# A change to a kernel

A Trainium2 kernel in Tile for eight cores. Each change is traced through the code before it is run; then its result is given, and at the end why.

## The inputs

From the reference program:

~~~python
kernel_name = 'mk_adj_preln_d4_adj_r2_3ce88e'
~~~

The reference program's inputs, by name, type and shape, before any split over the cores:

~~~text
x: bfloat16 [32, 256, 128]
adj: bfloat16 [256, 256]
L0_gnn_q: bfloat16 [128, 128]
L0_gnn_k: bfloat16 [128, 128]
L0_gnn_v: bfloat16 [128, 128]
L1_gnn_weight_1: bfloat16 [128, 128, 7]
L2_gnn_others_weight: bfloat16 [128, 128]
L2_gnn_self_weight: bfloat16 [128, 128]
L2_gnn_att_weight: bfloat16 [256, 1]
L3_gnn_W: bfloat16 [2, 128, 128]
L3_gnn_e: bfloat16 [1, 128]
L3_gnn_bias: bfloat16 [128]
~~~

## The kernel

This version passes the check below.

~~~python
from concourse import bass, mybir
F32 = mybir.dt.float32
BF = mybir.dt.bfloat16
ACTF = mybir.ActivationFunctionType
ALU = mybir.AluOpType
AX = mybir.AxisListType
ENG = mybir.EngineType
NEG = -9000000000000000.0
NB = 4
BIAS = {"V": 0.3, "G": 0.0}
KEEP_WARM = 0.7
EPS = 1e-5
LNEXP = "natural_log_exp_and_others"
EXPTANH = "exp_and_others"
def input_shard_spec():
    return {"x": (("core_a", "core_b", "hbm"), None, None)}
class Strand:
    def __init__(self, gen, prio, t):
        self.gen, self.prio, self.last = gen, prio, t
        self.ready, self.eng = t, None
        self.req = None
class Order:
    def __init__(self, banks, loads, filler):
        self.filler = filler
        self.bank_at = {b: 0.0 for b in banks}
        self.done = dict(loads)
        self.free = {}
        self.columns, self.rates = {}, {}
        self.strands = []
    def tensor_time(self, cost, t):
        k = int((t + 3.55) / 3.413)
        if k not in self.rates:
            full = self.columns.get(k - 1, 0) >= 3060
            self.rates[k] = (2.0 if self.rates.get(k - 1, 1.2) > 1.2 else 2.4) if full else 1.2
        self.columns[k] = self.columns.get(k, 0) + 2000 * cost
        return 2.0 * cost / self.rates[k]
    def add(self, gen, prio, t=0.0):
        s = Strand(gen, prio, t)
        self.strands.append(s)
        self.step(s, None)
    def step(self, s, value):
        while True:
            try:
                s.req = s.gen.send(value)
            except StopIteration:
                self.strands.remove(s)
                return
            value = None
            if s.req[0] == "free":
                for b in s.req[1]:
                    self.bank_at[b] = s.last
            elif s.req[0] == "freeat":
                self.add(self.free_after(*s.req[1:]), 0, s.last)
            elif s.req[0] == "wait":
                s.req = ("op", (("none", 0.0),), s.req[1], None, True)
                return
            elif s.req[0] == "spawn":
                self.add(s.req[1], s.req[2], s.last)
            else:
                return
    def free_after(self, banks, deps):
        yield ("op", (("none", 0.0),), deps, None, True)
        yield ("free", banks)
    def start(self, s):
        r = s.req
        if r[0] == "banks":
            if len(self.bank_at) < r[1]:
                return None
            return max(s.last, sorted(self.bank_at.values())[r[1] - 1])
        _, ways, deps, name, chained = r
        t = (s.ready if ways[0][0] == s.eng == "P" else s.last) if chained else 0.0
        for d in deps:
            if d not in self.done:
                return None
            t = max(t, self.done[d])
        s.way = min(ways, key=lambda w: max(t, self.free.get(w[0], 0.0)) + w[1] + BIAS.get(w[0], 0.0))
        return max(t, self.free.get(s.way[0], 0.0))
    def run(self):
        while self.strands:
            best = None
            for s in self.strands:
                t = self.start(s)
                if t is not None and (best is None or (t, s.prio) < best[:2]):
                    best = (t, s.prio, s)
            assert best is not None, [s.req for s in self.strands]
            t, _, s = best
            if s.req[0] == "banks":
                got = sorted(self.bank_at, key=self.bank_at.get)[:s.req[1]]
                for b in got:
                    del self.bank_at[b]
                s.last = max(s.last, t)
                self.step(s, got)
                continue
            _, _, deps, name, chained = s.req
            eng, cost = s.way
            if eng == "none":
                s.last = t
                self.step(s, eng)
                continue
            if eng == "P":
                at = self.free.get("P", 0.5)
                until = at + (t - at) * KEEP_WARM - 0.1
                idle = [b for b, freed in self.bank_at.items() if freed <= at]
                while idle and at < until:
                    self.filler(idle[0])
                    at += self.tensor_time(0.128, at)
                cost = self.tensor_time(cost, max(t, at))
            if not (eng == s.eng == "P"):
                s.ready = s.last
            s.eng = eng
            self.free[eng] = t + cost
            end = t + cost + (0.2 if eng == "P" else 0.14)
            s.last = max(s.last, end)
            if name is not None:
                self.done[name] = end
            self.step(s, eng)
def op(eng, cost, deps=(), name=None, chained=True):
    return ("op", ((eng, cost),), deps, name, chained)
def alt(ways, deps=(), name=None, chained=True):
    return ("op", ways, deps, name, chained)
def kernel(tc, ins, outs):
    nc = tc.nc
    V, S, G, T = nc.vector, nc.scalar, nc.gpsimd, nc.tensor
    with (
        tc.tile_pool(name="const", bufs=1) as cp,
        tc.tile_pool(name="psum", bufs=1, space=bass.MemoryType.PSUM) as pp,
    ):
        def cst(shape, dt, name):
            return cp.tile(shape, dt, name=name)
        own = [pp.tile([128, 512], F32, name=f"own{b}") for b in range(NB)]
        banks = [pp.tile([128, 512], F32, name=f"bank{i}") for i in range(4)]
        def flipped(b):
            return own[b][:, 0:128].bitcast(BF)
        x0 = cst([128, NB, 2, 128], BF, "x0")
        adj = cst([128, 2, 256], BF, "adj")
        qk = cst([128, 2, 128], BF, "qk")
        vw = cst([128, 128], BF, "vw")
        w1r = cst([128, 128, 7], BF, "w1r")
        wos = cst([128, 2, 128], BF, "wos")
        att = cst([128, 2], BF, "att")
        w3 = cst([128, 2, 128], BF, "w3")
        ecol = cst([128, 1], BF, "ecol")
        elast = cst([128, 1], BF, "elast")
        bias2 = cst([1, 2, 128], BF, "bias2")
        for u in range(2):
            nc.sync.dma_start(out=x0[:, 2 * u:2 * u + 2],
                              in_=ins["x"][2 * u:2 * u + 2].rearrange("b (p t) c -> p b t c", t=2))
        nc.scalar.dma_start(out=qk[:, 0], in_=ins["L0_gnn_q"][:, :])
        nc.scalar.dma_start(out=qk[:, 1], in_=ins["L0_gnn_k"][:, :])
        nc.sync.dma_start(out=adj[:], in_=ins["adj"].rearrange("(p t) j -> p t j", t=2))
        nc.scalar.dma_start(out=vw[:], in_=ins["L0_gnn_v"][:, :])
        nc.sync.dma_start(out=w1r[:], in_=ins["L1_gnn_weight_1"][:, :, :])
        nc.sync.dma_start(out=wos[:, 0], in_=ins["L2_gnn_others_weight"][:, :])
        nc.sync.dma_start(out=wos[:, 1], in_=ins["L2_gnn_self_weight"][:, :])
        nc.sync.dma_start(out=att[:], in_=ins["L2_gnn_att_weight"].rearrange("(t f) o -> f (t o)", t=2))
        nc.sync.dma_start(out=w3[:], in_=ins["L3_gnn_W"].rearrange("g c o -> c g o"))
        nc.sync.dma_start(out=ecol[:], in_=ins["L3_gnn_e"].rearrange("o r -> r o"))
        nc.sync.dma_start(out=elast[:], in_=ins["L3_gnn_e"][0:1, 127:128].broadcast_to([128, 1]))
        for t in range(2):
            nc.sync.dma_start(out=bias2[:, t], in_=ins["L3_gnn_bias"].rearrange("(o c) -> o c", o=1))
        loads = dict(x0=2.5, x1=3.5, qk=3.6, adj=4.2, vw=4.2, w1r=5.2, wos=5.6, att=6.2, w3=6.5, ecol=7.0)
        warm = cst([128, 256], BF, "warm")
        identf = cst([128, 128], F32, "identf")
        ident = cst([128, 128], BF, "ident")
        epst = cst([128, 1], F32, "epst")
        mhalf = cst([128, 2], F32, "mhalf")
        onesb = cst([128, 128], BF, "onesb")
        AT = cst([128, 2, 256], BF, "AT")
        A2T = cst([128, 2, 256], BF, "A2T")
        A3T = cst([128, 2, 256], BF, "A3T")
        adjv = adj[:].rearrange("p t (j s) -> p t s j", s=2)
        mqk = cst([128, 128], BF, "mqk")
        vx = cst([128, 129], BF, "vx")
        wc = cst([128, 4, 129], BF, "wc")
        wx = cst([128, 2, 129], BF, "wx")
        wu = cst([128, 2, 2], BF, "wu")
        mk = cst([128, 512], BF, "mk")
        halves = cst([128, 2], BF, "halves")
        cx = cst([128, 129], BF, "cx")
        perm = cst([128, 2, 128], F32, "perm")
        mb = cst([128, 2, 2, 64], F32, "mb")
        m2 = cst([128, 2, 2, 64], BF, "m2")
        ntb = cst([128, 2], F32, "ntb")
        cnt = cst([128, 2], F32, "cnt")
        A4T = cst([128, 2, 256], BF, "A4T")
        dg = cst([128, 2, 128], BF, "dg")
        hv = [cst([128, 2, 130], BF, f"hv{b}") for b in range(NB)]
        xc = [cst([128, 2, 130], BF, f"xc{b}") for b in range(NB)]
        mv = [cst([128, 2, 2], F32, f"mv{b}") for b in range(NB)]
        every = [cst([128, 8, 256], BF, f"every{b}") for b in range(NB)]
        yo = [cst([128, 2, 128], BF, f"yo{b}") for b in range(NB)]
        x4 = [[cst([128, 2, 130], BF, f"x{l}_{b}") for b in range(NB)] for l in range(4)]
        def flat(t):
            return t.rearrange("p a b -> p (a b)")
        def wide(s, n):
            return s.unsqueeze(2).broadcast_to([128, 2, n])
        def copy(e, out, in_):
            (S.copy if e == "A" else V.tensor_copy)(out, in_)
        def scale(e, out, in_, by):
            if e == "A":
                S.activation(out, in_, ACTF.Copy, scale=by)
            else:
                (V if e == "V" else G).tensor_scalar(out, in_, by, None, op0=ALU.mult)
        def tt(e, out, a, b, f):
            (V if e == "V" else G).tensor_tensor(out, a, b, op=f)
        def ts(e, *args, **kw):
            (V if e == "V" else G).tensor_scalar(*args, **kw)
        def psum_copy(n, deps=(), name=None, chained=True):
            return alt((("A", 0.051 + n / 1200), ("V", 0.065 + n / 960)), deps, name, chained)
        def first():
            yield op("V", 0.1)
            V.memset(warm[:], 0.0)
            yield op("V", 0.01)
            V.memset(epst[:], EPS)
            yield op("V", 0.01)
            V.memset(mhalf[:], -0.5)
            yield op("V", 0.15, name="ones")
            V.memset(onesb[:], 1.0)
            yield op("G", 0.5)
            G.memset(identf[:], 1.0)
            yield op("G", 0.24)
            G.affine_select(out=identf[:], in_=identf[:], pattern=[[-1, 128]], compare_op=ALU.is_equal,
                            fill=0.0, base=0, channel_multiplier=1)
            yield op("G", 0.23, name="ident")
            G.tensor_copy(ident[:], identf[:])
            yield op("V", 0.01)
            V.memset(halves[:], 0.0)
            yield op("V", 0.01)
            V.memset(halves[0:64, 0:1], 1.0)
            yield op("V", 0.01, name="halves")
            V.memset(halves[64:128, 1:2], 1.0)
            for b in range(NB):
                yield op("G", 0.03, name=("hvone", b))
                G.memset(hv[b][:, :, 129:130], 1.0)
        def setup_qk():
            yield op("A", 1.3, name="tab0")
            S.preload_act_table_set(EXPTANH)
            (k,) = yield ("banks", 1)
            p = banks[k][:].bitcast(BF)
            yield op("P", 0.06, ("qk", "ident"))
            T.transpose(p[:, 0:128], qk[:, 0], ident[:])
            yield op("P", 0.06)
            T.transpose(p[:, 128:256], qk[:, 1], ident[:])
            qkT = cst([128, 2, 128], BF, "qkT")
            e = yield psum_copy(256)
            copy(e, flat(qkT[:]), p[:, :256])
            m = banks[k][:, 256:384]
            yield op("P", 0.06)
            T.matmul(m, lhsT=qkT[:, 0], rhs=qkT[:, 1], start=True, stop=True)
            e = yield psum_copy(128, name="mqk")
            copy(e, mqk[:], m)
            yield ("free", [k])
        def transpose4(dst, blocks, deps, name):
            (k,) = yield ("banks", 1)
            p = banks[k][:].bitcast(BF)
            for tj in range(2):
                for ti in range(2):
                    yield op("P", 0.06, deps)
                    T.transpose(p[:, (tj * 2 + ti) * 128:(tj * 2 + ti + 1) * 128], blocks[:, ti, tj], ident[:])
            e = yield psum_copy(512, name=name)
            copy(e, flat(dst[:]), p[:, 0:512])
            yield ("free", [k])
        def centering():
            yield op("V", 0.2, ("ident",))
            V.tensor_scalar(cx[:, 0:128], identf[:], 1.0 / 128, None, op0=ALU.subtract)
            yield op("V", 0.06, name="cx")
            V.memset(cx[:, 128:129], 1.0 / 128)
        def bf_copy(n, deps=(), name=None):
            return alt((("A", 0.051 + n / 1200), ("V", 0.065 + n / 1920)), deps, name)
        def setup_v():
            (k,) = yield ("banks", 1)
            p = banks[k][:].bitcast(BF)
            yield op("P", 0.06, ("vw", "ident"))
            T.transpose(p[:, 0:128], vw[:], ident[:])
            vT = cst([128, 128], BF, "vT")
            e = yield bf_copy(128)
            copy(e, vT[:], p[:, 0:128])
            m = banks[k][:, 256:385]
            yield op("P", 0.06, ("cx",))
            T.matmul(m, lhsT=vT[:], rhs=cx[:], start=True, stop=True)
            e = yield psum_copy(129, name="vx")
            copy(e, vx[:], m)
            yield ("free", [k])
        def setup_powers():
            for dst, src, need, name in ((A2T, AT, ("AT",), "A2T"), (A3T, A2T, (), "A3T")):
                (k,) = yield ("banks", 1)
                m = banks[k][:]
                for tj in range(2):
                    for tk in range(2):
                        yield op("P", 0.12, need)
                        T.matmul(m[:, tj * 256:(tj + 1) * 256], lhsT=adjv[:, tk, tj], rhs=src[:, tk],
                                 start=(tk == 0), stop=(tk == 1))
                e = yield psum_copy(512, name=name)
                copy(e, flat(dst[:]), m)
                yield ("free", [k])
        def setup_w1():
            (k,) = yield ("banks", 1)
            p = banks[k][:].bitcast(BF)
            w1v = w1r[:].rearrange("c o k -> c k o")
            for n in range(7):
                yield op("P", 0.06, ("w1r", "ident"))
                T.transpose(p[:, n * 128:(n + 1) * 128], w1v[:, n], ident[:])
            w1T = cst([128, 7, 128], BF, "w1T")
            e = yield bf_copy(896)
            copy(e, flat(w1T[:]), p[:, 0:896])
            yield ("free", [k])
            for half in range(2):
                (k,) = yield ("banks", 1)
                m = banks[k][:, 0:258]
                for n in range(2):
                    w = (1 + 2 * half + n) % 4
                    parts = (w, w + 3) if w else (0,)
                    for part in parts:
                        yield op("P", 0.06, ("cx",))
                        T.matmul(m[:, n * 129:(n + 1) * 129], lhsT=w1T[:, part], rhs=cx[:],
                                 start=(part == parts[0]), stop=(part == parts[-1]))
                e = yield psum_copy(258, name="wc")
                copy(e, flat(wc[:, 2 * half:2 * half + 2]), m)
                yield ("free", [k])
        def setup_w2():
            (k,) = yield ("banks", 1)
            p = banks[k][:].bitcast(BF)
            for n in range(2):
                yield op("P", 0.06, ("wos", "ident"))
                T.transpose(p[:, n * 128:(n + 1) * 128], wos[:, n], ident[:])
            woT = cst([128, 2, 128], BF, "woT")
            e = yield bf_copy(256)
            copy(e, flat(woT[:]), p[:, 0:256])
            m = banks[k][:, 256:258]
            yield op("P", 0.03, ("att",))
            T.matmul(m, lhsT=woT[:, 0], rhs=att[:], start=True, stop=True)
            def columns():
                (j,) = yield ("banks", 1)
                mm = banks[j][:, 0:258]
                for n in range(2):
                    yield op("P", 0.06, ("cx",))
                    T.matmul(mm[:, n * 129:(n + 1) * 129], lhsT=woT[:, n], rhs=cx[:], start=True, stop=True)
                e = yield psum_copy(258, name="wx")
                copy(e, flat(wx[:]), mm)
                yield ("free", [j])
            yield ("spawn", columns(), 4.5)
            ua = cst([128, 2], F32, "ua")
            yield op("V", 0.07)
            V.tensor_copy(ua[:], m)
            yield ("free", [k])
            yield op("V", 0.07)
            V.tensor_copy(wu[:, :, 1], ua[:])
            yield op("V", 0.07, name="wu")
            V.tensor_tensor(wu[:, :, 0], ua[:, 0:1].broadcast_to([128, 2]), ua[:, 1:2].broadcast_to([128, 2]), op=ALU.add)
        def setup_perm():
            yield op("G", 0.24)
            G.memset(perm[:], 0.0)
            for base in (0, -128):
                yield op("G", 0.35, name="perm")
                G.affine_select(out=perm[:], in_=perm[:], pattern=[[1, 2], [2, 128]], compare_op=ALU.not_equal,
                                fill=1.0, base=base, channel_multiplier=-1)
        def setup_masks():
            ATv = AT[:].rearrange("p k (t i) -> p k t i", t=2)
            yield op("G", 0.82, ("AT",), "mb")
            G.tensor_scalar(mb[:], ATv[:, :, :, 0:64], 0.0, NEG, op0=ALU.is_le, op1=ALU.mult)
            (k,) = yield ("banks", 1)
            mkv = mk[:].rearrange("p (t j s) -> p t s j", t=2, s=2)
            num = banks[k][:, 0:4].rearrange("p (k h) -> p k h", k=2)
            for tk in range(2):
                for t in range(2):
                    yield op("P", 0.02, ("mk", "halves"))
                    T.matmul(num[:, tk], lhsT=mkv[:, t, tk], rhs=halves[:], start=(t == 0), stop=(t == 1))
            nu = cst([128, 2, 2], F32, "nu")
            yield op("V", 0.07)
            V.tensor_copy(nu[:], num)
            yield ("free", [k])
            allz = cst([128, 2], F32, "allz")
            yield op("V", 0.07)
            V.tensor_scalar(ntb[:], nu[:, :, 1], 0.0, -NEG, op0=ALU.is_le, op1=ALU.mult)
            yield op("V", 0.07, chained=False)
            V.tensor_tensor(allz[:], nu[:, :, 0], nu[:, :, 1], op=ALU.add)
            yield op("V", 0.07)
            V.tensor_scalar(allz[:], allz[:], 0.0, None, op0=ALU.is_le)
            yield op("V", 0.07, name="masks")
            V.scalar_tensor_tensor(cnt[:], allz[:], 128.0, nu[:, :, 1], op0=ALU.mult, op1=ALU.add)
            for k in range(2):
                yield op("G", 0.6, name="m2", chained=(k == 0))
                G.tensor_scalar(m2[:, k], ATv[:, k, :, 64:128], 0.0, allz[:, k:k + 1], op0=ALU.is_gt, op1=ALU.max)
        def setup_l3():
            tri = cst([128, 128], F32, "tri")
            yield op("G", 0.14)
            G.memset(tri[:], 1.0)
            yield op("G", 0.24)
            G.affine_select(out=tri[:], in_=tri[:], pattern=[[1, 128]], compare_op=ALU.is_gt,
                            fill=0.0, base=0, channel_multiplier=-1)
            iof = cst([128, 128], F32, "iof")
            yield op("G", 0.18)
            G.iota(iof[:], pattern=[[1, 128]], base=0, channel_multiplier=0, allow_small_or_imprecise_dtypes=True)
            iop = cst([128, 1], F32, "iop")
            yield op("G", 0.08)
            G.iota(iop[:], pattern=[[0, 1]], base=-255, channel_multiplier=1, allow_small_or_imprecise_dtypes=True)
            onesr = cst([128, 512], BF, "onesr")
            yield op("G", 0.46)
            G.memset(onesr[:], 1.0)
            yield op("V", 0.2, ("adj",), "mk")
            V.tensor_scalar(mk[:], flat(adj[:]), 0.0, None, op0=ALU.is_gt)
            mbn = cst([128, 512], F32, "mbn")
            def side():
                e = yield alt((("G", 1.88), ("V", 0.4)), name="mbn")
                ts(e, mbn[:], mk[:], 1.0, -NEG, op0=ALU.subtract, op1=ALU.mult)
            yield ("spawn", side(), 50)
            cum = cst([128, 512], F32, "cum")
            yield op("V", 1.12)
            V.tensor_tensor_scan(cum[:], onesr[:], mk[:], 0.0, op0=ALU.mult, op1=ALU.add)
            (k,) = yield ("banks", 1)
            off = banks[k][:, 0:1]
            yield op("P", 0.06)
            T.matmul(off, lhsT=tri[:], rhs=cum[:, 511:512], start=True, stop=True)
            offs = cst([128, 3], F32, "offs")
            yield op("V", 0.07)
            V.tensor_copy(offs[:, 0:1], off)
            yield ("free", [k])
            yield op("V", 0.07)
            V.tensor_tensor(offs[:, 1:2], offs[:, 0:1], cum[:, 511:512], op=ALU.add)
            yield op("V", 0.07, name="offs")
            V.tensor_scalar(offs[:, 2:3], offs[:, 0:1], -256.0, None, op0=ALU.add)
            oh = cst([128, 128], BF, "oh")
            oh2 = cst([128, 128], BF, "oh2")
            def side2():
                e = yield alt((("G", 0.57), ("V", 0.26)))
                ts(e, oh[:], iof[:], offs[:, 0:1], None, op0=ALU.is_ge)
                e = yield alt((("G", 0.57), ("V", 0.26)))
                ts(e, oh2[:], iof[:], offs[:, 1:2], None, op0=ALU.is_lt)
                e = yield alt((("G", 0.38), ("V", 0.14)), name="oh")
                tt(e, oh[:], oh[:], oh2[:], ALU.mult)
            yield ("spawn", side2(), 45)
            rk = cst([128, 512], BF, "rk")
            yield op("V", 0.4)
            V.tensor_scalar(rk[:], cum[:], offs[:, 2:3], 0.0, op0=ALU.add, op1=ALU.min)
            e = yield alt((("V", 0.34), ("G", 1.1)))
            tt(e, rk[:], rk[:], mk[:], ALU.mult)
            aw = cst([128, 512], F32, "aw")
            def side3():
                e = yield alt((("G", 1.9), ("V", 0.4)), ("ecol",))
                ts(e, aw[:], rk[:], -128.0, elast[:], op0=ALU.is_ge, op1=ALU.mult)
                e = yield alt((("G", 1.22), ("V", 0.6)), ("mbn",), "aw")
                tt(e, aw[:], aw[:], mbn[:], ALU.add)
            yield ("spawn", side3(), 46)
            em = cst([128, 1], F32, "em")
            yield op("V", 0.13)
            V.tensor_scalar(em[:], iop[:], -128.0, ecol[:], op0=ALU.is_lt, op1=ALU.mult)
            yield ("wait", ("oh",))
            (k,) = yield ("banks", 1)
            p = banks[k][:].bitcast(BF)
            yield op("P", 0.06)
            T.transpose(p[:, :128], oh[:], ident[:])
            ohT = cst([128, 128], BF, "ohT")
            yield op("V", 0.19)
            V.tensor_scalar(ohT[:], p[:, :128], em[:], None, op0=ALU.mult)
            yield ("free", [k])
            (k,) = yield ("banks", 1)
            gg = banks[k][:]
            yield op("P", 0.25, ("oh",))
            T.matmul(gg, lhsT=oh[:], rhs=rk[:], start=True, stop=True)
            sel = cst([128, 512], BF, "sel")
            yield op("V", 0.66)
            V.tensor_scalar(sel[:], gg, iop[:], None, op0=ALU.is_equal)
            yield ("free", [k])
            (k,) = yield ("banks", 1)
            vv = banks[k][:]
            yield op("P", 0.25)
            T.matmul(vv, lhsT=ohT[:], rhs=sel[:], start=True, stop=True)
            av = cst([128, 512], F32, "av")
            rm = cst([128, 2], F32, "rm")
            for t in range(2):
                yield op("V", 0.35, ("aw",))
                V.tensor_tensor_reduce(av[:, t * 256:(t + 1) * 256], vv[:, t * 256:(t + 1) * 256],
                                       aw[:, t * 256:(t + 1) * 256], scale=1.0, scalar=-3.0e38,
                                       op0=ALU.add, op1=ALU.max, accum_out=rm[:, t:t + 1])
            yield ("free", [k])
            yield op("V", 0.07)
            V.tensor_scalar(rm[:], rm[:], -1.0, None, op0=ALU.mult)
            rz = cst([128, 2], F32, "rz")
            ae = cst([128, 514], BF, "ae")
            for t in range(2):
                yield op("A", 0.5, chained=(t == 0))
                S.activation(ae[:, t * 256:(t + 1) * 256], av[:, t * 256:(t + 1) * 256], ACTF.Exp,
                             bias=rm[:, t:t + 1], accum_out=rz[:, t:t + 1])
            yield op("V", 0.08)
            V.reciprocal(rz[:], rz[:])
            for t in range(2):
                e = yield alt((("V", 0.2), ("A", 0.4)), chained=(t == 0))
                scale(e, ae[:, t * 256:(t + 1) * 256], ae[:, t * 256:(t + 1) * 256], rz[:, t:t + 1])
            diag = ae[:].rearrange("p (t x) -> p t x", t=2)[:, :, 0:256].rearrange("p t (j s) -> p t j s", s=2)[:, :, :, 0]
            e = yield alt((("V", 0.34), ("G", 0.62)), name="dg")
            tt(e, dg[:], diag, ident[:].unsqueeze(1).broadcast_to([128, 2, 128]), ALU.mult)
            e = yield alt((("V", 0.34), ("G", 0.62)))
            tt(e, diag, diag, dg[:], ALU.subtract)
            yield from transpose4(A4T, ae[:, 0:512].rearrange("p (t j s) -> p t s j", t=2, s=2), (), "A4T")
        def relu(e, out, in_):
            if e == "A":
                S.activation(out, in_, ACTF.Relu)
            else:
                V.tensor_scalar(out, in_, 0.0, None, op0=ALU.max)
        sc0 = 1.0 / (8.0 * 128.0 ** 0.5)
        tanhs = tuple(("tanh", b) for b in range(NB))
        def tables():
            yield op("A", 1.3, tanhs, "tab2")
            S.preload_act_table_set(LNEXP)
        rstd = {(l, b): cst([128, 2], F32, f"rs{l}_{b}") for l in range(1, 4) for b in range(NB)}
        rs_0 = {}
        def stats(b):
            sb_ = cst([128, 2, 6], F32, f"sb{b}")
            for t in range(2):
                yield op("V", 0.2, (f"x{b // 2}",), chained=(t == 0))
                V.bn_stats(sb_[:, t], x0[:, b, t])
            for t in range(2):
                yield op("V", 0.08, name=("mv", b), chained=(t == 0))
                V.bn_aggr(mv[b][:, t], sb_[:, t])
            yield ("spawn", residual0(b), b + 20)
            ve = cst([128, 2], F32, f"ve{b}")
            yield op("V", 0.07)
            V.tensor_scalar(ve[:], mv[b][:, :, 1], EPS, None, op0=ALU.add)
            rs_0[b] = cst([128, 2], F32, f"rs0_{b}")
            yield op("G", 0.67)
            G.tensor_tensor(rs_0[b][:], ve[:], mhalf[:], op=ALU.pow)
            yield ("spawn", layer0(b), b - 8)
        def residual0(b):
            yield op("G", 0.13)
            G.tensor_copy(xc[b][:, :, 128], mv[b][:, :, 0])
            for t in range(2):
                e = yield alt((("G", 0.57), ("V", 0.17)), name=("xc", b), chained=(t == 0))
                ts(e, xc[b][:, t, 0:128], x0[:, b, t], mv[b][:, t, 0:1], None, op0=ALU.subtract)
        def layer0(b):
            rs = rs_0[b]
            z = cst([128, 2, 128], BF, f"z{b}")
            hp = flipped(b)
            for t in range(2):
                yield op("V", 0.22, chained=(t == 0))
                V.tensor_scalar(z[:, t], x0[:, b, t], mv[b][:, t, 0:1], rs[:, t:t + 1],
                                op0=ALU.subtract, op1=ALU.mult)
            for t in range(2):
                yield op("P", 0.06, ("ident",))
                T.transpose(hp[:, t * 128:(t + 1) * 128], z[:, t], ident[:])
            hT = cst([128, 2, 128], BF, f"hT0_{b}")
            e = yield alt((("A", 0.26), ("V", 0.2)))
            relu(e, flat(hT[:]), hp)
            gp = own[b][:, 256:512]
            yield op("P", 0.12, ("mqk",))
            T.matmul(gp, lhsT=mqk[:], rhs=flat(hT[:]), start=True, stop=True)
            def values():
                (k,) = yield ("banks", 1)
                hvv = banks[k][:, 0:258].rearrange("p (t c) -> p t c", t=2)
                for t in range(2):
                    yield op("P", 0.06, ("vx",))
                    T.matmul(hvv[:, t], lhsT=hT[:, t], rhs=vx[:], start=True, stop=True)
                e = yield psum_copy(258, (("hvone", b),), ("hv", b))
                copy(e, hv[b][:, :, 0:129], hvv)
                yield ("free", [k])
            gT = cst([128, 256], BF, f"gT{b}")
            yield ("spawn", values(), b + 0.5)
            e = yield psum_copy(256)
            copy(e, gT[:], gp)
            (k,) = yield ("banks", 1)
            sT = banks[k][:]
            for t in range(2):
                yield op("P", 0.12)
                T.matmul(sT[:, t * 256:(t + 1) * 256], lhsT=hT[:, t], rhs=gT[:], start=True, stop=True)
            th = cst([128, 512], F32, f"th{b}")
            yield op("A", 0.48, ("tab0",), ("tanh", b))
            S.activation(th[:], sT, ACTF.Tanh, scale=sc0)
            yield ("free", [k])
            ex = cst([128, 512], BF, f"ex{b}")
            yield op("A", 0.52)
            S.activation(ex[:], th[:], ACTF.Exp, scale=8.0)
            pm = cst([128, 2, 256], BF, f"pm{b}")
            yield op("V", 0.34, ("AT",))
            V.tensor_tensor(flat(pm[:]), ex[:], flat(AT[:]), op=ALU.mult)
            o = own[b][:, 252:512].rearrange("p (t c) -> p t c", t=2)
            for ti in range(2):
                for tm in range(2):
                    yield op("P", 0.06, (("hv", b),))
                    T.matmul(o[:, ti], lhsT=pm[:, tm, ti * 128:(ti + 1) * 128], rhs=hv[b][:, tm],
                             start=(tm == 0), stop=(tm == 1))
            rc = cst([128, 2], F32, f"rc{b}")
            yield op("V", 0.08)
            V.reciprocal(rc[:], o[:, :, 129])
            x1 = x4[0][b]
            for ti in range(2):
                yield op("V", 0.27, (("xc", b),), ("x1", b), chained=(ti == 0))
                V.scalar_tensor_tensor(x1[:, ti, 0:129], o[:, ti, 0:129], rc[:, ti:ti + 1], xc[b][:, ti, 0:129],
                                       op0=ALU.mult, op1=ALU.add)
            yield ("spawn", layer1(b), b)
        def norm(b, l, x):
            hp = flipped(b)
            yield ("spawn", spread(b, l, x), b + 0.05)
            for t in range(2):
                yield op("P", 0.06, ((f"x{l}", b),))
                T.transpose(hp[:, t * 128:(t + 1) * 128], x[:, t, 0:128], ident[:])
            hT = cst([128, 2, 128], BF, f"hT{l}_{b}")
            e = yield alt((("V", 0.2), ("A", 0.26)))
            relu(e, flat(hT[:]), hp)
            return hT
        def spread(b, l, x):
            sq = cst([128, 2, 128], BF, f"sq{l}_{b}")
            ss = cst([128, 2], F32, f"ss{l}_{b}")
            for t in range(2):
                e = yield alt((("A", 0.29), ("V", 0.21)), ((f"x{l}", b),), chained=(t == 0))
                if e == "A":
                    S.activation(sq[:, t], x[:, t, 0:128], ACTF.Square, accum_out=ss[:, t:t + 1])
                else:
                    V.tensor_tensor_reduce(sq[:, t], x[:, t, 0:128], x[:, t, 0:128], scale=1.0, scalar=0.0,
                                           op0=ALU.mult, op1=ALU.add, accum_out=ss[:, t:t + 1])
            lg = cst([128, 2], F32, f"lg{l}_{b}")
            yield op("A", 0.16, ("tab2",))
            S.activation(lg[:], ss[:], ACTF.Ln, bias=epst[:], scale=1.0 / 128)
            yield op("A", 0.1, name=(f"rs{l}", b))
            S.activation(rstd[l, b][:], lg[:], ACTF.Exp, scale=-0.5)
        def layer1(b):
            x = x4[0][b]
            hT = yield from norm(b, 1, x)
            means = own[b][:, 130:138].rearrange("p (t k) -> p t k", t=2)
            for t in range(2):
                yield op("P", 0.02, ("wc",))
                T.matmul(means[:, t], lhsT=hT[:, t], rhs=wc[:, :, 128], start=True, stop=True)
            zz = cst([128, 2, 4, 129], BF, f"zz{b}")
            rs = rstd[1, b]
            def part(t):
                (k,) = yield ("banks", 1)
                m = banks[k][:]
                yield op("P", 0.27)
                T.matmul(m, lhsT=hT[:, t], rhs=wc[:, :, 0:128], start=True, stop=True)
                e = yield alt((("A", 0.57), ("V", 0.66)), (("rs1", b),), ("zz", t, b))
                scale(e, zz[:, t, :, 0:128], m.rearrange("p (k o) -> p k o", k=4), rs[:, t:t + 1])
                yield ("free", [k])
            for t in range(2):
                yield ("spawn", part(t), b + 0.1 * t)
            yield op("V", 0.08, (("rs1", b),))
            V.tensor_tensor(zz[:, :, :, 128], means, wide(rs[:], 4), op=ALU.mult)
            yield ("wait", (("zz", 0, b), ("zz", 1, b)))
            y = own[b][:, 254:512].rearrange("p (t c) -> p t c", t=2)
            yield op("P", 0.13)
            T.matmul(y, lhsT=ident[:], rhs=x[:, :, 0:129], start=True, stop=False)
            for t in range(2):
                for n, a in enumerate((AT, A2T, A3T)):
                    for tj in range(2):
                        yield op("P", 0.065, ("A3T",), chained=False)
                        T.matmul(y[:, t], lhsT=a[:, tj, t * 128:(t + 1) * 128], rhs=zz[:, tj, n, 0:129],
                                 start=False, stop=False)
            yield op("P", 0.13, chained=False)
            T.matmul(y, lhsT=ident[:], rhs=zz[:, :, 3], start=False, stop=True)
            x2 = x4[1][b]
            e = yield psum_copy(258, name=("x2", b))
            copy(e, x2[:, :, 0:129], y)
            yield ("spawn", layer2(b), b)
        def layer2(b):
            x = x4[1][b]
            hT = yield from norm(b, 2, x)
            uu = own[b][:, 138:142].rearrange("p (t c) -> p t c", t=2)
            pm = own[b][:, 142:146].rearrange("p (t g) -> p t g", t=2)
            sbp = own[b][:, 146:276]
            for t in range(2):
                yield op("P", 0.02, ("wu",))
                T.matmul(uu[:, t], lhsT=hT[:, t], rhs=wu[:, t], start=True, stop=True)
                yield op("P", 0.02, ("wx",))
                T.matmul(pm[:, t], lhsT=hT[:, t], rhs=wx[:, :, 128], start=True, stop=True)
            ws = cst([128, 2, 130], BF, f"ws2_{b}")
            h2 = cst([128, 2, 130], BF, f"h2_{b}")
            rs = rstd[2, b]
            def project():
                (k,) = yield ("banks", 1)
                hu = banks[k][:, 0:256].rearrange("p (t c) -> p t c", t=2)
                sl = banks[k][:, 256:512].rearrange("p (t c) -> p t c", t=2)
                for g, o in enumerate((hu, sl)):
                    for t in range(2):
                        yield op("P", 0.06, ("wx",))
                        T.matmul(o[:, t], lhsT=hT[:, t], rhs=wx[:, g, 0:128], start=True, stop=True)
                yield op("V", 0.33, name=("ws2", b))
                V.tensor_tensor(ws[:, :, 0:128], sl, wide(rs[:], 128), op=ALU.mult)
                yield op("V", 0.33, (("zs", b),), ("h2", b), chained=False)
                V.tensor_tensor(h2[:, :, 0:128], hu, wide(zs[:], 128), op=ALU.mult)
                yield ("free", [k])
            def keep():
                yield op("V", 0.07)
                V.tensor_tensor(ws[:, :, 128], pm[:, :, 1], rs[:], op=ALU.mult)
            us = cst([128, 4], F32, f"us{b}")
            yield op("V", 0.07, (("rs2", b),))
            V.tensor_tensor(us[:].rearrange("p (t c) -> p t c", t=2), uu, wide(rs[:], 2), op=ALU.mult)
            yield op("V", 0.07)
            V.tensor_tensor(us[:, 1:2], us[:, 1:2], us[:, 3:4], op=ALU.add)
            lr = cst([128, 3], F32, f"lr{b}")
            yield op("V", 0.07)
            V.scalar_tensor_tensor(lr[:], us[:, 0:3], 0.1, us[:, 0:3], op0=ALU.mult, op1=ALU.max)
            yield ("spawn", keep(), b + 0.5)
            for tk in range(2):
                yield op("P", 0.1, ("perm",))
                T.matmul(sbp[:, 128 + tk:129 + tk], lhsT=perm[:, tk], rhs=lr[:, 1:2], start=True, stop=True)
            for h in range(2):
                yield op("P", 0.25, chained=False)
                T.matmul(sbp[h * 64:(h + 1) * 64, 0:128], lhsT=lr[:, 2 * h:2 * h + 1].broadcast_to([128, 64]),
                         rhs=identf[:], start=True, stop=True)
            ntt = cst([128, 2], F32, f"ntt{b}")
            yield op("V", 0.07, ("masks",))
            V.scalar_tensor_tensor(ntt[:], sbp[:, 128:130], -1.0, ntb[:], op0=ALU.mult, op1=ALU.add)
            e = cst([128, 2, 2, 64], F32, f"e{b}")
            mx = cst([128, 2], F32, f"mx{b}")
            for j in range(2):
                yield op("V", 0.21, ("mb",), chained=False)
                V.tensor_tensor_reduce(e[:, j], sbp[:, 0:128].rearrange("p (i t) -> p t i", t=2), mb[:, j],
                                       scale=1.0, scalar=-3.0e38, op0=ALU.add, op1=ALU.max, accum_out=mx[:, j:j + 1])
            nm = cst([128, 2], F32, f"nm{b}")
            yield op("V", 0.07)
            V.scalar_tensor_tensor(nm[:], mx[:], -1.0, ntt[:], op0=ALU.mult, op1=ALU.min)
            P = cst([128, 2, 2, 128], BF, f"P{b}")
            dd = cst([128, 2], F32, f"dd{b}")
            cc = cst([128, 2], F32, f"cc{b}")
            zs = cst([128, 2], F32, f"zs{b}")
            zc = cst([128, 2], F32, f"zc{b}")
            def upper():
                yield op("V", 0.07, ("m2",))
                V.tensor_tensor(dd[:], nm[:], ntt[:], op=ALU.subtract)
                yield op("A", 0.1, name=("cc", b))
                S.activation(cc[:], dd[:], ACTF.Exp)
                for j in range(2):
                    e = yield alt((("G", 0.57), ("V", 0.17)), name=("Pu", b), chained=(j == 0))
                    ts(e, P[:, j, :, 64:128], m2[:, j], cc[:, j:j + 1], None, op0=ALU.mult)
            def count():
                yield op("V", 0.07, (("cc", b),), ("zc", b))
                V.tensor_tensor(zc[:], cc[:], cnt[:], op=ALU.mult)
            yield ("spawn", project(), b + 0.2)
            yield ("spawn", upper(), b - 0.1)
            yield ("spawn", count(), b + 0.3)
            for j in range(2):
                yield op("A", 0.39, chained=(j == 0))
                S.activation(P[:, j, :, 0:64], e[:, j], ACTF.Exp, bias=nm[:, j:j + 1], accum_out=zs[:, j:j + 1])
            yield op("V", 0.07, (("zc", b),))
            V.tensor_tensor(zs[:], zs[:], zc[:], op=ALU.add)
            yield op("V", 0.08)
            V.reciprocal(zs[:], zs[:])
            yield op("V", 0.07, name=("zs", b))
            V.tensor_tensor(zs[:], zs[:], rs[:], op=ALU.mult)
            yield op("V", 0.07, chained=False)
            V.tensor_tensor(h2[:, :, 128], pm[:, :, 0], zs[:], op=ALU.mult)
            yield ("wait", (("Pu", b), ("h2", b), ("ws2", b)))
            o = own[b][:, 254:512].rearrange("p (t c) -> p t c", t=2)
            yield op("P", 0.13)
            T.matmul(o, lhsT=ident[:], rhs=x[:, :, 0:129], start=True, stop=False)
            for t in range(2):
                for j in range(2):
                    yield op("P", 0.06, (("Pu", b), ("h2", b)), chained=False)
                    T.matmul(o[:, t], lhsT=P[:, j, t], rhs=h2[:, j, 0:129], start=False, stop=False)
            yield op("P", 0.13, (("ws2", b),), chained=False)
            T.matmul(o, lhsT=ident[:], rhs=ws[:, :, 0:129], start=False, stop=True)
            x3 = x4[2][b]
            e = yield psum_copy(258, name=("x3", b))
            copy(e, x3[:, :, 0:129], o)
            yield ("spawn", layer3(b), b)
        def layer3(b):
            x = x4[2][b]
            hT = yield from norm(b, 3, x)
            (k,) = yield ("banks", 1)
            m = banks[k][:].rearrange("p (t g c) -> p t g c", t=2, g=2)
            for t in range(2):
                yield op("P", 0.12, ("w3",), chained=False)
                T.matmul(m[:, t], lhsT=hT[:, t], rhs=w3[:], start=True, stop=True)
            rs = rstd[3, b]
            h01 = cst([128, 2, 2, 128], BF, f"h01_{b}")
            e = yield alt((("A", 0.72), ("V", 0.6)), (("rs3", b),))
            if e == "A":
                for t in range(2):
                    scale(e, h01[:, t], m[:, t], rs[:, t:t + 1])
            else:
                V.tensor_tensor(h01[:].rearrange("p t g c -> p t (g c)"), m.rearrange("p t g c -> p t (g c)"),
                                wide(rs[:], 256), op=ALU.mult)
            yield ("free", [k])
            yield ("wait", ("A4T",))
            op3 = own[b][:, 254:512].rearrange("p (t c) -> p t c", t=2)
            yield op("P", 0.13)
            T.matmul(op3, lhsT=ident[:], rhs=x[:, :, 0:129], start=True, stop=False)
            o = op3[:, :, 0:128]
            for t in range(2):
                yield op("P", 0.06, ("dg",), chained=False)
                T.matmul(o[:, t], lhsT=dg[:, t], rhs=h01[:, t, 0], start=False, stop=False)
                for tj in range(2):
                    yield op("P", 0.06, ("A4T",), chained=False)
                    T.matmul(o[:, t], lhsT=A4T[:, tj, t * 128:(t + 1) * 128], rhs=h01[:, tj, 1],
                             start=False, stop=False)
            yield op("P", 0.13, ("ones",), chained=False)
            T.matmul(o, lhsT=onesb[0:1], rhs=bias2[:], start=False, stop=True)
            yield op("V", 0.34)
            V.tensor_tensor(yo[b][:], o, x[:, :, 128:129].broadcast_to([128, 2, 128]), op=ALU.add)
            yield op("G", 0.1)
            inc = cc_.remote_dma_broadcast_einops(every[b][:], flat(yo[b][:]), remote_sem=cc_.sems[b],
                                                  repeat="R p f -> S p R f")
            cc_.wait_inc(cc_.sems[b], inc, acquire=[every[b][:]])
            nc.sync.dma_start(
                out=outs[0].rearrange("(r b) (p t) c -> b p r (t c)", b=NB, t=2)[b],
                in_=every[b][:])
        with tc.collective(replica_groups=[list(range(8))], shared_outs=[e[:] for e in every], sems=NB) as cc_:
            with tc.manual_schedule(engines={ENG.PE, ENG.Activation, ENG.DVE, ENG.Pool}):
                def filler(k):
                    T.matmul(banks[k][:, 0:256], lhsT=warm[:, 0:128], rhs=warm[:], start=True, stop=True)
                order = Order(range(4), loads, filler)
                order.add(first(), -10)
                order.add(tables(), -5)
                order.add(setup_qk(), -4)
                for b in range(NB):
                    order.add(stats(b), b - 9)
                order.add(setup_v(), -3)
                order.add(transpose4(AT, adjv, ("adj", "ident"), "AT"), -2)
                order.add(centering(), -3.5)
                order.add(setup_powers(), 1.5)
                order.add(setup_w1(), -0.5)
                order.add(setup_w2(), 4.4)
                order.add(setup_perm(), 31)
                order.add(setup_masks(), 4.6)
                order.add(setup_l3(), 5)
                order.run()
~~~

## The check

Each version is built for the chip and then run in the instruction-level simulator with its race detector on. The run must end, and the outputs must be finite and agree with the reference within bounds. A version can fail by a data race, a semaphore race, a deadlock, NaN or inf, wrong values, a read of memory that it has not written, or a refusal by the build. The simulator fills memory that was never written with NaN and refuses most reads of bytes that still belong to an earlier tile. Tile gives a tile its slot at its first write; tiles of one tag take their slots in the order in which the code first writes them, while other ready work may be reordered; a deadlock over slots is found when the kernel is built. The race detector takes semaphore waits and drains, with what follows from them, as order. Queue order serves between TensorE's matmuls and transposes, except in the row-tile case below; on another engine it does not order a compute instruction's write after an earlier compute instruction's read, whatever the distance. It also counts as data races, when nothing orders them, two engines on one PSUM bank and 32-partition quadrant, reads included; two matmuls from different row tiles of one tiling mode into one bank and quadrant; and two Pool instructions in which different Q7 cores both read or both write the same 16 partitions, the cores being counted from each operand's start partition. A wait on an engine's compute instruction covers its earlier compute instructions. Most reads of SBUF or PSUM bytes last written under another tensor's name are refused, padding included.

## Change 1, to the kernel above

~~~diff
--- before.py
+++ after.py
@@ -1,4 +1,6 @@
 from concourse import bass, mybir
+from concourse.libnrt import PhysicalAddress
+from concourse.replica_groups import get_dma_mask_from_physical, logical_to_physical_core_id
 F32 = mybir.dt.float32
 BF = mybir.dt.bfloat16
 ACTF = mybir.ActivationFunctionType
@@ -7,7 +9,7 @@
 ENG = mybir.EngineType
 NEG = -9000000000000000.0
 NB = 4
-BIAS = {"V": 0.3, "G": 0.0}
+BIAS = {"V": 0.0, "G": -0.5}
 KEEP_WARM = 0.7
 EPS = 1e-5
 LNEXP = "natural_log_exp_and_others"
@@ -173,7 +175,7 @@
         vx = cst([128, 129], BF, "vx")
         wc = cst([128, 4, 129], BF, "wc")
         wx = cst([128, 2, 129], BF, "wx")
-        wu = cst([128, 2, 2], BF, "wu")
+        wu = cst([128, 2, 4], BF, "wu")
         mk = cst([128, 512], BF, "mk")
         halves = cst([128, 2], BF, "halves")
         cx = cst([128, 129], BF, "cx")
@@ -189,6 +191,7 @@
         mv = [cst([128, 2, 2], F32, f"mv{b}") for b in range(NB)]
         every = [cst([128, 8, 256], BF, f"every{b}") for b in range(NB)]
         yo = [cst([128, 2, 128], BF, f"yo{b}") for b in range(NB)]
+        pieces = [[slice(0, 128)]] * (NB - 1) + [[slice(0, 64), slice(64, 128)]]
         x4 = [[cst([128, 2, 130], BF, f"x{l}_{b}") for b in range(NB)] for l in range(4)]
         def flat(t):
             return t.rearrange("p a b -> p (a b)")
@@ -338,15 +341,17 @@
                 e = yield psum_copy(258, name="wx")
                 copy(e, flat(wx[:]), mm)
                 yield ("free", [j])
+                yield op("G", 0.1, name="wu")
+                G.tensor_copy(wu[:, :, 2:4], wx[:, :, 128].unsqueeze(1).broadcast_to([128, 2, 2]))
             yield ("spawn", columns(), 4.5)
             ua = cst([128, 2], F32, "ua")
             yield op("V", 0.07)
             V.tensor_copy(ua[:], m)
             yield ("free", [k])
-            yield op("V", 0.07)
-            V.tensor_copy(wu[:, :, 1], ua[:])
-            yield op("V", 0.07, name="wu")
-            V.tensor_tensor(wu[:, :, 0], ua[:, 0:1].broadcast_to([128, 2]), ua[:, 1:2].broadcast_to([128, 2]), op=ALU.add)
+            yield op("G", 0.1)
+            G.tensor_copy(wu[:, :, 1], ua[:])
+            yield op("G", 0.1, name="wu2")
+            G.tensor_tensor(wu[:, :, 0], ua[:, 0:1].broadcast_to([128, 2]), ua[:, 1:2].broadcast_to([128, 2]), op=ALU.add)
         def setup_perm():
             yield op("G", 0.24)
             G.memset(perm[:], 0.0)
@@ -651,14 +656,11 @@
         def layer2(b):
             x = x4[1][b]
             hT = yield from norm(b, 2, x)
-            uu = own[b][:, 138:142].rearrange("p (t c) -> p t c", t=2)
-            pm = own[b][:, 142:146].rearrange("p (t g) -> p t g", t=2)
+            uu = own[b][:, 138:146].rearrange("p (t c) -> p t c", t=2)
             sbp = own[b][:, 146:276]
             for t in range(2):
-                yield op("P", 0.02, ("wu",))
+                yield op("P", 0.02, ("wu", "wu2"))
                 T.matmul(uu[:, t], lhsT=hT[:, t], rhs=wu[:, t], start=True, stop=True)
-                yield op("P", 0.02, ("wx",))
-                T.matmul(pm[:, t], lhsT=hT[:, t], rhs=wx[:, :, 128], start=True, stop=True)
             ws = cst([128, 2, 130], BF, f"ws2_{b}")
             h2 = cst([128, 2, 130], BF, f"h2_{b}")
             rs = rstd[2, b]
@@ -675,24 +677,24 @@
                 yield op("V", 0.33, (("zs", b),), ("h2", b), chained=False)
                 V.tensor_tensor(h2[:, :, 0:128], hu, wide(zs[:], 128), op=ALU.mult)
                 yield ("free", [k])
+            us = cst([128, 2, 4], F32, f"us{b}")
             def keep():
-                yield op("V", 0.07)
-                V.tensor_tensor(ws[:, :, 128], pm[:, :, 1], rs[:], op=ALU.mult)
-            us = cst([128, 4], F32, f"us{b}")
+                e = yield alt((("G", 0.13), ("V", 0.07)))
+                (G if e == "G" else V).tensor_copy(ws[:, :, 128], us[:, :, 3])
             yield op("V", 0.07, (("rs2", b),))
-            V.tensor_tensor(us[:].rearrange("p (t c) -> p t c", t=2), uu, wide(rs[:], 2), op=ALU.mult)
-            yield op("V", 0.07)
-            V.tensor_tensor(us[:, 1:2], us[:, 1:2], us[:, 3:4], op=ALU.add)
-            lr = cst([128, 3], F32, f"lr{b}")
-            yield op("V", 0.07)
-            V.scalar_tensor_tensor(lr[:], us[:, 0:3], 0.1, us[:, 0:3], op0=ALU.mult, op1=ALU.max)
+            V.tensor_tensor(us[:], uu, wide(rs[:], 4), op=ALU.mult)
             yield ("spawn", keep(), b + 0.5)
+            yield op("V", 0.07)
+            V.tensor_tensor(us[:, 0, 1:2], us[:, 0, 1:2], us[:, 1, 1:2], op=ALU.add)
+            lr = cst([128, 2, 2], F32, f"lr{b}")
+            yield op("V", 0.07)
+            V.scalar_tensor_tensor(lr[:], us[:, :, 0:2], 0.1, us[:, :, 0:2], op0=ALU.mult, op1=ALU.max)
             for tk in range(2):
                 yield op("P", 0.1, ("perm",))
-                T.matmul(sbp[:, 128 + tk:129 + tk], lhsT=perm[:, tk], rhs=lr[:, 1:2], start=True, stop=True)
+                T.matmul(sbp[:, 128 + tk:129 + tk], lhsT=perm[:, tk], rhs=lr[:, 0, 1:2], start=True, stop=True)
             for h in range(2):
                 yield op("P", 0.25, chained=False)
-                T.matmul(sbp[h * 64:(h + 1) * 64, 0:128], lhsT=lr[:, 2 * h:2 * h + 1].broadcast_to([128, 64]),
+                T.matmul(sbp[h * 64:(h + 1) * 64, 0:128], lhsT=lr[:, h, 0:1].broadcast_to([128, 64]),
                          rhs=identf[:], start=True, stop=True)
             ntt = cst([128, 2], F32, f"ntt{b}")
             yield op("V", 0.07, ("masks",))
@@ -711,6 +713,7 @@
             cc = cst([128, 2], F32, f"cc{b}")
             zs = cst([128, 2], F32, f"zs{b}")
             zc = cst([128, 2], F32, f"zc{b}")
+            rz = cst([128, 2], F32, f"rz{b}")
             def upper():
                 yield op("V", 0.07, ("m2",))
                 V.tensor_tensor(dd[:], nm[:], ntt[:], op=ALU.subtract)
@@ -731,11 +734,11 @@
             yield op("V", 0.07, (("zc", b),))
             V.tensor_tensor(zs[:], zs[:], zc[:], op=ALU.add)
             yield op("V", 0.08)
-            V.reciprocal(zs[:], zs[:])
+            V.reciprocal(rz[:], zs[:])
             yield op("V", 0.07, name=("zs", b))
-            V.tensor_tensor(zs[:], zs[:], rs[:], op=ALU.mult)
+            V.tensor_tensor(zs[:], rz[:], rs[:], op=ALU.mult)
             yield op("V", 0.07, chained=False)
-            V.tensor_tensor(h2[:, :, 128], pm[:, :, 0], zs[:], op=ALU.mult)
+            V.tensor_tensor(h2[:, :, 128], us[:, :, 2], rz[:], op=ALU.mult)
             yield ("wait", (("Pu", b), ("h2", b), ("ws2", b)))
             o = own[b][:, 254:512].rearrange("p (t c) -> p t c", t=2)
             yield op("P", 0.13)
@@ -750,6 +753,17 @@
             e = yield psum_copy(258, name=("x3", b))
             copy(e, x3[:, :, 0:129], o)
             yield ("spawn", layer3(b), b)
+        def gather(out, dst, src, sem):
+            for arm in tc.SwitchCoreId([ENG.Pool, ENG.SP], n=128):
+                rank = arm.logical % 8
+                phys = [logical_to_physical_core_id(arm.logical - rank + r) for r in range(8)]
+                to = PhysicalAddress.from_phys(phys[0])
+                masks = [get_dma_mask_from_physical(p, phys[0]) for p in phys]
+                cc_.remote_dma(dst[:, rank], src, remote_sem=sem, pid=to.pnc, routing_id=to.rid,
+                               dma_engine_mask=masks[rank])
+                if rank == 0:
+                    cc_.wait_inc(sem, sum(m.bit_count() for m in masks), acquire=[dst])
+                    nc.sync.dma_start(out=out, in_=dst)
         def layer3(b):
             x = x4[2][b]
             hT = yield from norm(b, 3, x)
@@ -782,16 +796,14 @@
                              start=False, stop=False)
             yield op("P", 0.13, ("ones",), chained=False)
             T.matmul(o, lhsT=onesb[0:1], rhs=bias2[:], start=False, stop=True)
+            out = outs[0].rearrange("(r b) (p t) c -> b p r (t c)", b=NB, t=2)[b]
             yield op("V", 0.34)
             V.tensor_tensor(yo[b][:], o, x[:, :, 128:129].broadcast_to([128, 2, 128]), op=ALU.add)
-            yield op("G", 0.1)
-            inc = cc_.remote_dma_broadcast_einops(every[b][:], flat(yo[b][:]), remote_sem=cc_.sems[b],
-                                                  repeat="R p f -> S p R f")
-            cc_.wait_inc(cc_.sems[b], inc, acquire=[every[b][:]])
-            nc.sync.dma_start(
-                out=outs[0].rearrange("(r b) (p t) c -> b p r (t c)", b=NB, t=2)[b],
-                in_=every[b][:])
-        with tc.collective(replica_groups=[list(range(8))], shared_outs=[e[:] for e in every], sems=NB) as cc_:
+            for n, part in enumerate(pieces[b]):
+                sem = cc_.sems[b + n]
+                yield op("G", 0.1, chained=(n == 0))
+                gather(out[part], every[b][part], flat(yo[b][part]), sem)
+        with tc.collective(replica_groups=[list(range(8))], shared_outs=[e[:] for e in every], sems=NB + 1) as cc_:
             with tc.manual_schedule(engines={ENG.PE, ENG.Activation, ENG.DVE, ENG.Pool}):
                 def filler(k):
                     T.matmul(banks[k][:, 0:256], lhsT=warm[:, 0:128], rhs=warm[:], start=True, stop=True)
@@ -809,5 +821,5 @@
                 order.add(setup_w2(), 4.4)
                 order.add(setup_perm(), 31)
                 order.add(setup_masks(), 4.6)
-                order.add(setup_l3(), 5)
+                order.add(setup_l3(), 0.5)
                 order.run()
~~~

### Trace

1. Inventory, in the diff's order.
   - Imports: `PhysicalAddress`, `get_dma_mask_from_physical`, `logical_to_physical_core_id`.
   - `BIAS`: the engine choice and the emission order of the whole program.
   - `wu` becomes [128,2,4]. `pieces` is added: one whole slice for b=0..2, two 64-partition slices for b=3.
   - `columns()`: a Pool copy from `wx` to `wu[:, :, 2:4]`, named "wu".
   - `setup_w2`: two ops move from V to Pool, the last named "wu2".
   - `layer2`: `pm` in own[b] goes, and `uu` takes columns 138:146. `us` becomes [128,2,4], `lr` becomes [128,2,2], `rz{b}` is new, and `keep` copies from `us`.
   - `gather`: an arm per core, a remote DMA to rank 0, and a wait and store on rank 0 only.
   - The tail of `layer3` loops over pieces. Semaphores go from NB to NB + 1. `setup_l3` priority goes from 5 to 0.5.

2. `wu` contents. Previously `wu[:, t, 0]` = ua0+ua1 and `wu[:, t, 1]` = ua[t], and they still are. `wx[:, :, 128]` is [128,2]; `unsqueeze(1)` gives [128,1,2], and the broadcast gives [128,2,2]. So `wu[:, t, 2+g] = wx[:, g, 128]` for both t. All four columns are written before the matmul is emitted, because it names `("wu", "wu2")`: "wu" comes after columns 2:4, and "wu2" comes after columns 1 and 0. Nothing unwritten is read.

3. Are the Pool operands legal? `ua`, `wu` and `wx` are all `cst` tiles in SBUF. PSUM `m` is still read by V (`V.tensor_copy(ua[:], m)`), so the rule that GpSimd cannot access PSUM is kept. Every operand starts at partition 0 and has 128 rows, so each Q7 core stays on its own 16 partitions from one Pool instruction to the next. The V-to-Pool edges come from tile tracking.

4. PSUM in own[b]. `uu` covers fp32 columns 138..145 and `sbp` covers 146..275, so they are adjacent and disjoint. `flipped` ends at column 127. Each matmul into `uu[:, t]` uses start=True. t=1 clears the bank's bits but not t=0's data, and nothing later accumulates onto t=0. The removed `pm` matmuls took their own groups with them. V now reads `uu` once, before the `sbp` matmuls, instead of reading `pm` late beside them.

5. Arithmetic of layer2. For t in 0,1: us[t,0] = rs·(sum part), us[t,1] = rs·ua[t] part, us[t,2] = rs·pm0, us[t,3] = rs·pm1. The old flat us[1]+=us[3] is the new `us[:, 0, 1:2]` plus `us[:, 1, 1:2]`. The old lr[1] is the new `lr[:, 0, 1:2]`, and the old lr[2h] is `lr[:, h, 0:1]`. The shapes `wide(rs[:], 4)` [128,2,4] and `uu` [128,2,4] agree.

6. Last column of h2: the old value was pm0·(rs/zs). The new one is `us[:, :, 2]` · `rz` = pm0·rs/zs, which is equal up to rounding. `rz` is written by `V.reciprocal(rz[:], zs[:])` before both readers. The tile name rz{b} differs from the "rz" of setup_l3. `ws[:, :, 128]` = us[t,3] = pm1·rs, as before.

7. `keep` carries no name, so could the last matmul, which reads `ws[:, :, 0:129]`, be emitted first? `keep` is spawned right after `us` is emitted, and its start is the `us` end or the chosen engine's free time. The last matmul waits for ("h2", b), behind the lr chain, the sbp matmuls, nm, two exps of 0.39 and the zs chain, roughly 4 µs later on the model's clock. G gets a 0.5 preference over V, so the copy can trail G's queue by about 0.44 before V wins. That is far less than the gap.

8. A name that is set twice: ("Pu", b) exists after j=0 alone. Could the P matmul come before j=1? j=1 is unchained, so it starts at G's or V's free time. j=0 starts about 0.45 after nm, and j=1 ends near 1.7 even if both go to G. ("h2", b) comes near 2.0. The margin is modest but positive. Other Pool work ahead of j=1 raises V's attractiveness and moves it there. The same reasoning covers "perm", "m2" and "wc", whose readers come microseconds later.

9. Can the four shared banks deadlock in `Order`? `part(t)` holds a bank until rs1, which needs "tab2", which needs all four tanh, each of which needs a bank for `sT`. Parts of b=0 and b=1 could hold all four. Layer0 strands have priority b-8, and sT of b=3 is requested before its tanh, while part(0) for b=1 comes only after the exp, the pm product, the o matmuls, x1 and the norm of b=1. With one tanh/exp pair per µs on ScalarE, b=3 should ask first. `setup_l3` at 0.5 holds its banks across short work, and its wait on "oh" is met outside a bank; "aw" is waited for inside one and depends on side strands that need no bank. The exact clock is not computable here, so a small risk stays.

10. Gather indices. `out[part]` is [64 or 128, 8, 256]; `dst = every[b][part]` has the same shape. `dst[:, rank]` and `flat(yo[b][part])` are both [64 or 128, 256]. Ranks 0..7 fill eight disjoint rows, and r in the output is the rank. Trips: b=0 uses sems[0], b=2 uses sems[2], and b=3 uses sems[3] for 0:64 and sems[4] for 64:128. The five semaphores match NB + 1, so no semaphore is shared by two transfers in time.

11. Counts. Each source sends with `masks[rank]`, and rank 0 waits for the sum of the eight bit counts, its own send included. If one engine contributes one increment, the wait is met exactly when all eight have landed. The Trainium skill's DMA page says each participating engine posts a +1 after its data; what the remote call posts under a mask is in lines not printed. Ranks 1..7 receive no increment from these sends, and `cc_.wait_inc` stands only under `rank == 0`. `acquire=[dst]` orders the store after the wait.

12. Output on ranks 1..7. The earlier version stored on every core, and now only rank 0 stores. Whether the check reads the other cores' `outs` is not in the printed lines. If it did, those buffers would be unwritten. The deliberate `rank == 0` destination fits a result taken from the first core, but nothing here proves it.

13. Engines. `SwitchCoreId([ENG.Pool, ENG.SP], n=128)` covers both the Pool send and the SP store. The op is emitted in one scheduler step, so no other strand's instruction lands inside an arm. `yo[b]` is complete in program order before it. For b=3 the second piece is unchained but is emitted by the same generator after the V add.

14. Weighing. The layer2 rewrite is equal up to rounding, Pool stays in SBUF, the PSUM ranges are disjoint and the semaphore count matches. The riskiest new access is the remote write into `every[b][part][:, rank]` followed by the store, closed by `cc_.wait_inc(sem, sum(...), acquire=[dst])`. What remains open is the unwritten output on seven cores, followed by a schedule accident from the changed biases. A pass is the likelier forecast.

Verdict before the run: it passes the check (chance of passing: 66 in 100).

### Result

The version passed the check.

## Why change 1 passed

A near version read memory that it had not written, or went out of bounds:

~~~text
concourse.bass_interp.WorkerFailure: Worker process crashed during simulation: 5 (exit code 1), 7 (exit code 1)
Worker 5 raised RuntimeError: Attempt to read data for sbuf tensor every0_170 (id: 53) accessed memory that's uninitialized
(The other workers' errors are in this exception's `raised`, and on stderr.)
~~~

From that version to this one:

~~~diff
--- before.py
+++ after.py
@@ -754,6 +754,6 @@
             copy(e, x3[:, :, 0:129], o)
             yield ("spawn", layer3(b), b)
-        def gather(dst, src, sem):
-            for arm in tc.SwitchCoreId([ENG.Pool], n=128):
+        def gather(out, dst, src, sem):
+            for arm in tc.SwitchCoreId([ENG.Pool, ENG.SP], n=128):
                 rank = arm.logical % 8
                 phys = [logical_to_physical_core_id(arm.logical - rank + r) for r in range(8)]
@@ -764,4 +764,5 @@
                 if rank == 0:
                     cc_.wait_inc(sem, sum(m.bit_count() for m in masks), acquire=[dst])
+                    nc.sync.dma_start(out=out, in_=dst)
         def layer3(b):
             x = x4[2][b]
@@ -802,6 +803,5 @@
                 sem = cc_.sems[b + n]
                 yield op("G", 0.1, chained=(n == 0))
-                gather(every[b][part], flat(yo[b][part]), sem)
-                nc.sync.dma_start(out=out[part], in_=every[b][part])
+                gather(out[part], every[b][part], flat(yo[b][part]), sem)
         with tc.collective(replica_groups=[list(range(8))], shared_outs=[e[:] for e in every], sems=NB + 1) as cc_:
             with tc.manual_schedule(engines={ENG.PE, ENG.Activation, ENG.DVE, ENG.Pool}):
~~~

Every core pushes its `yo` into the destination named by `to = PhysicalAddress.from_phys(phys[0])`, so only rank 0's `every` tiles are ever written. The easiest place to break is the store that reads them. It now stands under `if rank == 0:`, so ranks 1 to 7 never read their own copy. On rank 0, `cc_.wait_inc(..., acquire=[dst])` executes nothing itself. It makes the later read of `dst` wait for the summed mask bits of all eight senders, and the eight `dst[:, rank]` rows fill the tile.

The near version had `nc.sync.dma_start(out=out[part], in_=every[b][part])` after the switch, so every core ran it. A dependent after the join waits for the largest arm count, and the join pads the other arms to it. Ranks 1 to 7 therefore passed the wait and read bytes nobody had written. The message shows exactly that: worker 5 stopped on uninitialized `every0_170`, and worker 7 crashed too (its text is not printed). The deciding rule, that a store's DMA may not read never-written SBUF, comes from the check; that only rank 0 is written comes from the code. The rest of the change, the `wu`/`us` rewrite included, ran clean in the simulator; a chip run is not run.

The trace in hindsight. Step 11 came closest to deciding it: "Ranks 1..7 receive no increment". It did not add that their `every` stays unwritten, so a store there would fail. Step 14 credits only `acquire=[dst]`; `if rank == 0:` is equally needed. Step 10's "no semaphore is shared by two transfers in time" is false: `sems[0]` gains from eight pushes, one per rank; only the five batches are separate. Recounting supports step 7's 0.44. Step 8's 0.45 is too early: it leaves out that the first exp of 0.39 holds ScalarE before `cc`. With all engines otherwise free, `cc` ends near 0.63, so both copies on G would end near 1.9, against ("h2", b) near 2.1. The margin stays positive. The result settles step 12's doubt about outputs on seven cores, step 11's about what a masked send posts, and step 9's about bank order, in the simulator. Steps 11 and 12 rested on lines left out; step 8's "microseconds later" was a guess.

To carry over. When a gather is changed from a broadcast to pushes at one rank, check that every read of the gathered buffer stands in that rank's arm, because a read after the join runs on cores whose copy was never written.
